# A change to a kernel

A Trainium2 kernel in raw Bass. Each change is traced through the code before it is run; then its result is given, and at the end why.

## The inputs

From the reference program:

~~~python
kernel_name = 'mk_prb_d2_jaxref_r8_2739e7'
~~~

The reference program's inputs, by name, type and shape:

~~~text
L0_attn_hidden_states: float32 [4, 512, 256]
L0_attn_w_qkv: float32 [768, 256]
L0_attn_b_qkv: float32 [768]
L0_attn_w_out: float32 [256, 256]
L0_attn_b_out: float32 [256]
L0_ffn_gate_weight: float32 [16, 256]
L0_ffn_w_gate: float32 [16, 256, 176]
L0_ffn_w_up: float32 [16, 256, 176]
L0_ffn_w_down: float32 [16, 176, 256]
L0_ffn_ws_gate: float32 [256, 352]
L0_ffn_ws_up: float32 [256, 352]
L0_ffn_ws_down: float32 [352, 256]
L1_attn_w_qkv: float32 [384, 256]
L1_attn_b_qkv: float32 [384]
L1_attn_w_out: float32 [256, 256]
L1_attn_b_out: float32 [256]
L1_ffn_W1: float32 [7, 256, 256]
L1_ffn_Wg: float32 [7, 256, 256]
L1_ffn_W2: float32 [7, 256, 256]
L1_ffn_Ws1: float32 [256, 256]
L1_ffn_Wsg: float32 [256, 256]
L1_ffn_Ws2: float32 [256, 256]
L1_ffn_gate_w: float32 [256, 7]
L1_ffn_gate_b: float32 [7]
L1_ffn_biases: float32 [7]
~~~

## The kernel

This version passes the check below. Parts that the changes do not touch are left out, as marked.

~~~python
import concourse.bass as bass
from concourse import mybir
from contextlib import ExitStack
P = 128
B, S, H = 4, 512, 256
T = B * S
TT = T // P
KH = H // P
QT = S // P
E0, TOP0, F0, FS0 = 16, 4, 176, 352
E1, TOP1, F1 = 7, 3, 256
NE, TOP, F = (E0, E1), (TOP0, TOP1), (F0, F1)
# ... lines 13 to 19 stand in the diff
WE0 = WR0 + 2 * 2 * F0 + H
WE1 = KH * 2 * WD
NCH1 = (E1 + 1) * KH
NFS0, NFS1 = 3, F1 // P
NG, R, HD = 8, 4, 8
EPS = 1e-5
AW0 = KH * 3 * H + KH * H + KH * E0
AW1 = KH * (H + 2 * NG * HD) + KH * H + KH * (E1 + 1)
NJ = T // P
CF0 = P + 1 + E0 * E0 + E1 * E1 + R
CF = CF0 + 2 * P + 16 + 80 + NJ + TT + 4 + 1
AWA = AW1 - KH * H
SBUF0 = 16512
BF = 6 + 3 + 2 * E1 + 2 * H
def program(nc, x_in, aw0_in, aw1_in, ws0_in, moe0_in, moe1_in, pad_in, const_in, bias_in, out):
    f32, f32r = mybir.dt.float32, mybir.dt.float32r
    ALU, ACT, AX = mybir.AluOpType, mybir.ActivationFunctionType, mybir.AxisListType
    ctx = ExitStack()
    with ctx:
        i32, u32 = mybir.dt.int32, mybir.dt.uint32
        def place(name, col, shape, dt=f32):
            return nc.alloc_sbuf_tensor_at(name, shape, dt, offset=SBUF0 + 4 * col)
        def sem(name):
            return ctx.enter_context(nc.semaphore(name))
        SM, M = 4096, 6688
        x = place("x", 0, [P, TT, H])
        const = place("const", SM, [P, CF])
        bias = place("bias", SM + 832, [P, BF])
        st = place("st", SM + 1368, [P, TT, 6])
        mv = place("mv", SM + 1464, [P, TT, 2])
        zero = place("zero", SM + 1496, [P, 2])
        rs = place("rs", SM + 1504, [P, 8, TT])
        lg = place("lg", SM + 1632, [P, TT, E0])
        pr = place("pr", SM + 1888, [P, TT, E0])
        slot = [place(f"slot{l}", SM + 2144 + 64 * l, [P, TT * TOP[l]], i32) for l in range(2)]
        wk = [place(f"wk{l}", SM + 2256 + 64 * l, [P, TT * TOP[l]]) for l in range(2)]
        eid = place("eid", SM + 2368, [P, 80], i32)
# ... lines 57 to 69 stand in the diff
        on = place("on", on1, [P, TT, H])
        def areas(l, cols):
            e, k = NE[l], TOP[l]
            shapes = {"r8": [TT, 8], "m8": [TT, 8], "i8": [TT, 8], "fi": [TT, k], "oh": [TT, k, e], "mask": [TT, e],
                      "tmp": [TT, k, e], "scan0": [25, e], "scan1": [25, e], "base": [TT, e], "cmpb": [2 * NPAIR[l] * e]}
            return {n: place(f"{n}_{l}", cols[n], [P] + s, u32 if n == "i8" else f32) for n, s in shapes.items()}
        rt = [areas(0, {"r8": rt0, "m8": rt0 + 128, "i8": rt0 + 256, "fi": rt0 + 384, "oh": rt0 + 448,
                        "mask": rt0 + 1472, "tmp": rt0 + 1728, "scan0": rt0 + 2752, "scan1": rt0 + 3152,
                        "base": rt0 + 3552, "cmpb": rt0 + 3808}),
              areas(1, {"r8": rt1, "m8": rt1 + 128, "i8": rt1 + 256, "fi": rt1 + 384, "oh": rt1 + 432,
                        "mask": rt1 + 768, "tmp": rt1 + 992, "scan0": rt1 + 1328, "scan1": rt1 + 1504,
                        "base": rt1 + 880, "cmpb": rt1})]
        wexp = [place("wexp0", M, [P, E0 * WE0], f32r), place("wexp1", M, [P, E1 * WE1], f32r)]
        ws_raw = place("ws_raw", M, [P, NFS0, WD])
        w_shared = [[place(f"wsh0_{f}", work0 + 2 * WD * f, [P, 2, WD], f32r) for f in range(NFS0)],
                    [place(f"wsh1_{f}", c, [P, 2, WD], f32r) for f, c in enumerate((xt1 + 8192, on1 + 4104))]]
        stage0 = place("stage0", stg0, [P, 3, WR0])
        stage1 = place("stage1", M + 34912, [P, 4, WD])
# ... lines 88 to 97 stand in the diff
        hbl = [place(f"hbl{l}", c + 1024, [P, 2, 2 * KH, P], f32r) for l, (a, c) in enumerate(two)]
        yb = [place(f"yb{l}", c + 2048, [P, 2, 2, H]) for l, (a, c) in enumerate(two)]
        yg = [[place(f"yg{l}_{b}", c, [P, TOP[l], QT, H]) for b, c in enumerate(at)] for l, at in
              enumerate(((xt1, xt1 + 8192, on1, M + 15872), [M + TOP[1] * QT * H * b for b in range(B)]))]
        shared = (work0 + 4608, M + 12288)
        hs_hi = [place(f"hs_hi{l}", c, [P, 4, S], f32r) for l, c in enumerate(shared)]
        hs_lo = [place(f"hs_lo{l}", c + 2048, [P, 4, S], f32r) for l, c in enumerate(shared)]
        sgs = [place(f"sgs{l}", c + 4096, [P, 2, S]) for l, c in enumerate(shared)]
        hhs = [place(f"hhs{l}", c + 5120, [P, 2, S]) for l, c in enumerate(shared)]
        psum = ctx.enter_context(nc.psum_tensor("psum", [P, 8, 512], f32))
        ident = const[:, 0:P]
        low = [const[:, P + 1:P + 1 + E0 * E0], const[:, P + 1 + E0 * E0:CF0 - R]]
        max_rows = const[:, CF0 - R:CF0]
        before, ones = const[:, CF0:CF0 + P], const[:, CF0 + P:CF0 + 2 * P]
        numbers = const[:, CF0 + 2 * P:CF0 + 2 * P + 16]
        blocks = const[:, CF0 + 2 * P + 16:CF0 + 2 * P + 96]
        fills = const[:, CF0 + 2 * P + 96:CF0 + 2 * P + 96 + NJ]
        token = const[:, CF - 5 - TT:CF - 5]
        choice = const[:, CF - 5:CF - 1]
        upper = const[:, CF - 1:CF]
        bq0, bq1 = bias[:, 0:6], bias[:, 6:9]
        gate_b, route_b = bias[:, 9:9 + E1], bias[:, 9 + E1:9 + 2 * E1]
        bo = [bias[:, BF - (2 - i) * H:BF - (1 - i) * H] for i in range(2)]
        def carve(tensor):
            at = [0]
            def take(*shape):
                n = 1
                for s in shape:
                    n *= s
                ap = tensor[:, at[0]:at[0] + n]
                at[0] += n
                if len(shape) == 2:
                    ap = ap.rearrange("p (a b) -> p a b", b=shape[1])
                if len(shape) == 3:
                    ap = ap.rearrange("p (a b c) -> p a b c", b=shape[1], c=shape[2])
                return ap
            return take
        def attention_weights(l, aw, nq, ng):
            take = carve(awr[l])
            a = [take(aw), take(aw)]
            q0, o0 = KH * ng, KH * ng + KH * nq
            return [(w[:, q0:o0].rearrange("p (k n) -> p k n", k=KH),
                     w[:, o0:aw].rearrange("p (k n) -> p k n", k=KH),
                     [w[:, k * ng:k * ng + P] for k in range(KH)]) for w in a], take
        (w0_hi, w0_lo), _ = attention_weights(0, AW0, 3 * H, E0)
        (w1_hi, w1_lo), _ = attention_weights(1, AW1, H + 2 * NG * HD, E1 + 1)
        work_r0, work_f0 = place("work_r0", work0, [P, 12288], f32r), place("work_f0", work0 + 12288, [P, 3088])
        tr, tf = carve(work_r0), carve(work_f0)
        qk_hi, qk_lo = tr(4, S), tr(4, S)
        v_hi, v_lo = tr(QT, H), tr(QT, H)
        p_hi, p_lo = tr(QT, S), tr(QT, S)
        c_hi, c_lo = tr(KH, S), tr(KH, S)
        vt = tf(KH, S)
        prob = tf(QT, S)
        sm = tf(4, QT)
        work_r1, work_f1 = place("work_r1", M, [P, 14336], f32r), place("work_f1", M + 14336, [P, 6192])
        tr, tf = carve(work_r1), carve(work_f1)
        qc, kc = tr(KH, 3, S), tr(3, S)
        qs = [tr(S) for _ in range(2)]
        km = [tr(R, S) for _ in range(4)]
        mz = tr(QT, P)
        qm_both = place("qm", on1 + 4104, [P, 2, S], f32r)
        qm = [qm_both[:, n, :] for n in range(2)]
        kv = tf(S)
        va = tf(QT, NG, 32)
        pt = [tf(R, S) for _ in range(2)]
        ot = tf(S)
        mx = tf(2, QT * R)
        rec = tf(QT * R)
        lt = [place("lt0", rt0 + 5088, [P, B, S]), work_f1[:, 1536:1536 + T].rearrange("p (b t) -> p b t", b=B)]
        s_x, s_c = [sem(f"s_xin{b}") for b in range(B)], sem("s_c")
        s_lt, s_lx, s_zero, s_nm = (sem(n) for n in ("s_lt", "s_lx", "s_zero", "s_nm"))
        s_raw, s_split, s_wh = sem("s_raw"), sem("s_split"), sem("s_wh")
        s_dve, s_xb, s_ve, s_rt = sem("s_dve"), sem("s_xb"), sem("s_ve"), sem("s_rt")
        s_xn, s_xnT, s_xh, s_xl = sem("s_xn"), sem("s_xnT"), sem("s_xh"), sem("s_xl")
        s_lg, s_ex, s_exd, s_lc = sem("s_lg"), sem("s_ex"), sem("s_exd"), sem("s_lc")
        a_pj, a_hi, a_lo, a_vt, a_vx = sem("a_pj"), sem("a_hi"), sem("a_lo"), sem("a_vt"), sem("a_vx")
        a_vh, a_vl, a_sc, a_m, a_n = sem("a_vh"), sem("a_vl"), sem("a_sc"), sem("a_m"), sem("a_n")
        a_e, a_r, a_p, a_pt, a_ph, a_pl = (sem(n) for n in ("a_e", "a_r", "a_p", "a_pt", "a_ph", "a_pl"))
        a_cx, a_ch, a_cl, a_o, a_y = (sem(n) for n in ("a_cx", "a_ch", "a_cl", "a_o", "a_y"))
        f_gu, f_s, f_h, f_hi, f_lo, f_dn, f_y = (sem(n) for n in ("f_gu", "f_s", "f_h", "f_hi", "f_lo", "f_dn", "f_y"))
        s_out = sem("s_out")
        m_mask, m_pre, m_tot, m_slot = (sem(n) for n in ("m_mask", "m_pre", "m_tot", "m_slot"))
        m_init, m_dc, m_scat = sem("m_init"), sem("m_dc"), sem("m_scat")
        m_ws, m_wsh, m_wsl = sem("m_ws"), sem("m_wsh"), sem("m_wsl")
        w_raw, w_hi, w_pool, w_dve = [sem(f"w_raw{i}") for i in range(3)], sem("w_hi"), sem("w_pool"), sem("w_dve")
        m_raw, m_whi, m_wlo, m_ps = [sem(f"m_raw{i}") for i in range(4)], sem("m_whi"), sem("m_wlo"), sem("m_ps")
        m_xb, m_st = ([sem(f"{n}{i}") for i in range(2)] for n in ("m_xb", "m_st"))
        m_ix, m_tx, m_xh, m_xl = (sem(n) for n in ("m_ix", "m_tx", "m_xh", "m_xl"))
        m_u, m_sg, m_h, m_pad = sem("m_u"), sem("m_sg"), sem("m_h"), sem("m_pad")
        m_th, m_hh, m_hl, m_d, m_y = (sem(n) for n in ("m_th", "m_hh", "m_hl", "m_d", "m_y"))
        m_yg, m_fin = [sem(f"m_yg{b}") for b in range(B)], sem("m_fin")
        def pairs(l, n):
            return n + l * NPAIR[0]
        def pairs_by_two(l, step, n):
            return step * (n + l * (NPAIR[0] // 2))
        def tiles(l, n):
            return n + l * B * NFS0
        def batches(l, n):
            return n + l * B
        def layers(l, n):
            return n + l
        def scattered(l, n):
            return n + l * 16 * TT * TOP0
        def choices(l, n):
            return 2 * (n + l * TOP0)
        def sums(l, b):
            return b if l == 0 else B - 1 + b
        b_pj, b_kv, b_hi, b_lo, b_vt, b_va = (sem(n) for n in ("b_pj", "b_kv", "b_hi", "b_lo", "b_vt", "b_va"))
        b_qd, b_kd, b_sn, b_mx = (sem(n) for n in ("b_qd", "b_kd", "b_sn", "b_mx"))
        b_m1, b_m2, b_mt, b_qm, b_st, b_ex = (sem(n) for n in ("b_m1", "b_m2", "b_mt", "b_qm", "b_st", "b_ex"))
# ... lines 209 to 215 stand in the diff
        BY_DVE = (5, 6, 7, 8, 10, 12, 14, 15)
        def low_ready(engine, e):
            if e in BY_DVE:
                engine.wait_ge(w_dve, BY_DVE.index(e) + 1)
            else:
                engine.wait_ge(w_pool, sum(n not in BY_DVE for n in range(e + 1)))
        def chunk(n):
            if n < E1 * KH:
                w = wexp[1][:, n * 2 * WD:(n + 1) * 2 * WD]
                return w[:, 0:WD], w[:, WD:2 * WD]
            return w_shared[1][n - E1 * KH][:, 0, :], w_shared[1][n - E1 * KH][:, 1, :]
        def expert0(e):
            return wexp[0][:, e * WE0:(e + 1) * WE0]
        def xt_bank(layer, b, k):
            return ((0, 2), (3, 0), (6, 7), (4, 5))[b][k] if layer == 1 else 2 * b + k
        PROJECTED = (0, 2, 1, 3, 4, 5)
        def routes(b, s):
            return isinstance(b, int) and b == 0 and s == NG
        def turns(s, following):
            never = QT * R
            return {"maxima": 1, "outputs": 6, "values": 4 if s == NG + 1 else never,
                    "project": 13 if following and NG - 3 <= s < NG else never}
        ring, read = {}, []
        def next_bank(engine, use, reader, value):
            if len(read) >= 3:
                engine.wait_ge(*read[-3])
            ring[use] = psum[:, (len(read) + 1) % 3, :]
            read.append((reader, value))
            return ring[use]
        @block.sync
        def _(sp):
            for b in range(B):
                sp.dma_start(x[:, b * QT:(b + 1) * QT, :],
                             x_in[b * S:(b + 1) * S, :].rearrange("(p t) h -> p t h", t=QT)).then_inc(s_x[b], 16)
            sp.dma_start(const[:], const_in).then_inc(s_c, 16)
            sp.dma_start(bias[:], bias_in).then_inc(s_c, 16)
            sp.dma_start(raw0[:], aw0_in).then_inc(s_raw, 16)
            sp.dma_start(ws_raw[:], ws0_in.rearrange("(f p) c -> p f c", p=P)).then_inc(m_ws, 16)
            sp.wait_ge(s_split, SPLIT_A0)
# ... lines 255 to 261 stand in the diff
                sp.dma_start(stage0[:, e % 3, :], moe0_in[e * P:(e + 1) * P, :]).then_inc(w_raw[e % 3], 16)
            def load_pair(l, j):
                if j >= 2:
                    sp.wait_ge(m_tx, pairs(l, j - 1))
                    sp.wait_ge(m_ix, pairs(l, j - 1))
                sp.dma_start(xb[l][:, j % 2], xg[l][j * 2 * P:(j + 1) * 2 * P, :].rearrange("(n p) h -> p n h", p=P)
                             ).then_inc(m_xb[j % 2], 16)
            def load_results(l, b, k):
                r = k * T + b * S
                sp.dma_start(yg[l][b][:, k], yk[l][r:r + S, :].rearrange("(p t) h -> p t h", t=QT)).then_inc(m_yg[b], 16)
            for e in range(8):
                load_expert(e)
            sp.wait_ge(m_scat, scattered(0, 16 * TT * TOP0))
            load_pair(0, 0)
            load_pair(0, 1)
            for e in range(8, 11):
                load_expert(e)
            more = {3: (11,), 4: (12,), 5: (13, 14), 6: (15,)}
            for j in range(2, NPAIR[0]):
                load_pair(0, j)
                for e in more.get(j, ()):
                    load_expert(e)
                if j == 12:
                    low_ready(sp, 13)
                    low_ready(sp, E0 - 1)
                    sp.dma_start(raw1[0][:], aw1_in[:, 0:AWA]).then_inc(s_raw, 16)
                    sp.dma_start(raw1[1][:], aw1_in[:, AWA:AW1]).then_inc(s_raw, 16)
            sp.wait_ge(s_split, SPLIT_A1)
            for i in range(2):
                sp.wait_ge(m_st[i], pairs_by_two(0, 32, NPAIR[0] // 2))
            for b in range(B):
                load_results(0, b, 0)
                load_results(0, b, 1)
            def stack_keys(u):
                b, g = u // NG, u % NG
                if g == 0:
                    sp.wait_ge(b_lo, 3 * b + (2 if b else 1))
                if u:
                    sp.wait_ge(b_kd, u * R * 16)
                if u < 4:
                    sp.wait_ge(b_km, u + 3)
                else:
                    sp.wait_ge(b_st, 2 * QT * (u - 3))
                for r in range(R):
                    sp.dma_start(km[u % 4][24 * r:24 * r + 24, r, :].bitcast(f32),
                                 kc[g * HD:(g + 1) * HD].bitcast(f32)).then_inc(b_kd, 16)
            def stack_queries(u):
                b, g = u // NG, u % NG
                if g % 4 == 0:
                    sp.wait_ge(b_lo, 3 * b + (3 if g else 1 if b else 2))
                if u:
                    sp.wait_ge(b_qd, u * 16)
                if u >= 2:
                    sp.wait_ge(b_qm, u - 1)
                else:
                    sp.wait_ge(b_km, u + 1)
                sp.dma_start(qs[u % 2][0:24 * R, :].bitcast(f32),
                             qc[g % 4 * 32:g % 4 * 32 + 32, g // 4].bitcast(f32)).then_inc(b_qd, 16)
            for u in range(B * NG):
                stack_keys(u)
                stack_queries(u)
            def load_weights(n):
                if n >= 4:
                    sp.wait_ge(m_wlo, n - 3)
                sp.dma_start(stage1[:, n % 4, :], moe1_in[n * P:(n + 1) * P, :]).then_inc(m_raw[n % 4], 16)
            for n in range(4):
                load_weights(n)
            sp.wait_ge(m_scat, scattered(1, 16 * TT * TOP1))
            sp.wait_ge(b_nt, 2 * B)
            load_pair(1, 0)
            load_pair(1, 1)
            for n in range(4, 12):
                load_weights(n)
            for j in range(2, NPAIR[1]):
                load_pair(1, j)
                for n in (2 * j + 8, 2 * j + 9):
                    if n < NCH1:
                        load_weights(n)
            for i in range(2):
                sp.wait_ge(m_st[i], pairs_by_two(1, 32, len(range(i, NPAIR[1], 2))))
            for b in range(B):
                for k in range(TOP1):
                    load_results(1, b, k)
            for b in range(B):
                sp.wait_ge(f_y, batches(1, b + 1))
                sp.wait_ge(m_fin, b + 1)
                sp.dma_start(out[b * S:(b + 1) * S, :].rearrange("(p t) h -> p t h", t=QT),
                             x[:, b * QT:(b + 1) * QT, :]).then_inc(s_out, 16)
            sp.wait_ge(s_out, 16 * B)
        @block.gpsimd
# ... lines 352 to 358 stand in the diff
                pool.wait_ge(s_ve, layer * B + b + 1)
                nc.gpsimd.tensor_tensor(rs[:, 2, b * QT:(b + 1) * QT], rs[:, 0, b * QT:(b + 1) * QT],
                                        zero[:, 1:2].broadcast_to([P, QT]), ALU.pow).then_inc(s_rt, 1)
            for b in range(B):
                root(0, b)
            def add_bias(layer, t):
                nc.gpsimd.tensor_tensor(x[:, t, :], x[:, t, :], bo[layer], ALU.add).then_inc(s_xb, 1)
            def dispatch(l, n):
                k, t = n // TT, n % TT
                if n == 0:
                    pool.wait_ge(m_slot, layers(l, 1))
                    pool.wait_ge(m_init, 2 * 16)
                    pool.wait_ge(s_xn, (l + 1) * TT)
                if t == 0:
                    if k:
                        pool.wait_ge(m_scat, scattered(l, 16 * TT * k))
                    def column(n):
                        return xn[l][:, :, H + n:H + n + 1].rearrange("p t o -> p (t o)")
                    nc.gpsimd.tensor_tensor(column(0), token, choice[:, k:k + 1].broadcast_to([P, TT]), ALU.add).then_inc(m_dc, 1)
                    high(column(1), wk[l][:].rearrange("p (t k) -> p t k", k=TOP[l])[:, :, k]).then_inc(m_dc, 1)
                    pool.wait_ge(m_dc, choices(l, k + 1))
                at = t * TOP[l] + k
                nc.gpsimd.indirect_dma_start(xg[l], bass.IndirectOffsetOnAxis(ap=slot[l][:, at:at + 1], axis=0),
                                             xn[l][:, t, :], None).then_inc(m_scat, 16)
            def results(l, j):
                pool.wait_ge(m_ix, pairs(l, j + 1))
                pool.wait_ge(m_y, pairs(l, j + 1))
                for i in range(2):
                    nc.gpsimd.indirect_dma_start(yk[l], bass.IndirectOffsetOnAxis(ap=dest[:, j % 8, i:i + 1], axis=0),
                                                 yb[l][:, j % 2, i, :], None).then_inc(m_st[j % 2], 16)
            def low_expert(e):
                w, r = expert0(e), stage0[:, e % 3, :]
                pool.wait_ge(w_hi, e + 1)
                down = slice(WR0 - H, WR0)
                nc.gpsimd.tensor_tensor(w[:, down], r[:, down], w[:, down].bitcast(f32), ALU.subtract)
                nc.gpsimd.tensor_tensor(w[:, WR0:WE0], r[:, 0:WE0 - WR0], w[:, 0:WE0 - WR0].bitcast(f32),
                                        ALU.subtract).then_inc(w_pool, 1)
            def add_results(b):
                pool.wait_ge(m_yg[b], 16 * (TOP0 + TOP1))
                nc.gpsimd.tensor_tensor(yg[1][b][:, 1], yg[1][b][:, 1], yg[1][b][:, 2], ALU.add).then_inc(m_ps, 1)
            for f in range(NFS0):
                pool.wait_ge(m_wsh, f + 1)
                nc.gpsimd.tensor_tensor(w_shared[0][f][:, 1, :], ws_raw[:, f, :], w_shared[0][f][:, 0, :].bitcast(f32),
                                        ALU.subtract).then_inc(m_wsl, 1)
            pool.wait_ge(s_c, 32)
            early = {0: 0, 20: 1, 24: 2, 44: 3, 48: 4}
            for n in range(TT * TOP0):
                if n in early:
                    low_expert(early[n])
                dispatch(0, n)
            low_expert(9)
            more = {0: (11,), 1: (13,)}
            for j in range(NPAIR[0]):
                results(0, j)
                for e in more.get(j, ()):
                    low_expert(e)
                if j == 2:
                    pool.wait_ge(a_y, B + 1)
                if 2 <= j < 2 + TT:
                    add_bias(0, j - 2)
                if j == 18:
                    for i, c in enumerate((slice(0, AWA), slice(AWA, AW1))):
# ... lines 421 to 441 left out
        def _(pe):
# ... lines 443 to 446 left out
            def tokens_t(layer, b):
                pe.wait_ge(s_xn, layer * TT + (b + 1) * QT)
                for k in range(KH):
                    for t in range(QT):
                        ins = nc.tensor.transpose(psum[:, xt_bank(layer, b, k), t * P:(t + 1) * P],
                                                  xn[layer][:, b * QT + t, k * P:(k + 1) * P], ident)
# ... lines 453 to 495 left out
            def pair_t(l, j):
# ... lines 497 to 499 left out
                for i in range(2):
                    for c in range(KH):
                        ins = nc.tensor.transpose(psum[:, 4, (i * KH + c) * P:(i * KH + c + 1) * P],
                                                  xb[l][:, j % 2, i, c * P:(c + 1) * P], ident)
                ins.then_inc(m_tx, 1)
            def pair_up(l, j, off):
# ... lines 506 to 509 left out
                for i in range(2):
                    o = psum[:, 2 * (j % 2) + i, 0:width]
                    for c in range(KH):
                        at = (c * width, WR0 + c * width) if l == 0 else (2 * c * WD, (2 * c + 1) * WD)
                        hi, lo = (wexp[l][:, bass.ds(off[i] + a, width)] for a in at)
                        nc.tensor.matmul(o, xbh[l][:, j % 2, i * KH + c, :], hi, start=c == 0, stop=False)
                        nc.tensor.matmul(o, xbh[l][:, j % 2, i * KH + c, :], lo, start=False, stop=False)
                        ins = nc.tensor.matmul(o, xbl[l][:, j % 2, i * KH + c, :], hi, start=False, stop=c == KH - 1)
# ... lines 518 to 824 left out
        def _(act):
# ... lines 826 to 831 left out
            def normalised(layer, b):
                act.wait_ge(s_nm, layer * B + b + 1)
                for t in range(b * QT, (b + 1) * QT):
                    nc.scalar.activation(xn[layer][:, t, 0:H], x[:, t, :], ACT.Identity, scale=rs[:, 4, t:t + 1],
# ... lines 836 to 853 left out
            def pair_high(l, j):
# ... lines 855 to 857 left out
                copy(xbh[l][:, j % 2].rearrange("p c t -> p (c t)"), psum[:, 4, :]).then_inc(m_xh, 1)
# ... lines 859 to 869 left out
            def pair_out(l, j):
# ... lines 871 to 873 left out
                act.wait_ge(m_ix, pairs(l, j + 1))
                for i in range(2):
                    ins = nc.scalar.activation(yb[l][:, j % 2, i, :], psum[:, 6, i * H:(i + 1) * H], ACT.Identity,
                                               scale=share[:, j % 8, i:i + 1])
# ... lines 878 to 897 left out
            def projections(b1, o0):
                for i, n in enumerate(PROJECTED[:4] if b1 == 0 else range(4)):
# ... lines 900 to 953 left out
            def more_experts(j):
                for e in {1: (8, 9), 2: (10, 11), 3: (12, 13), 4: (14, 15)}.get(j, ()):
                    high_expert(e)
                if j == 20:
                    act.wait_ge(s_raw, 3 * 16)
                    for i, c in enumerate((slice(0, AWA), slice(AWA, AW1))):
# ... lines 960 to 968 left out
            for n in range(2):
                copy(qs[n], zero[:, 0:1].broadcast_to([P, S])).then_inc(b_km, 1)
            for n in range(4):
                copy(km[n], max_rows.unsqueeze(2).broadcast_to([P, R, S])).then_inc(b_km, 1)
# ... lines 973 to 1056 left out
        def _(dve):
# ... lines 1058 to 1088 left out
            def take_logits(layer, ne):
# ... lines 1090 to 1093 left out
                else:
                    v.tensor_tensor(lg[:, :, 0:ne], logits, gate_b.unsqueeze(1).broadcast_to([P, TT, ne]),
# ... lines 1096 to 1106 left out
            def exponents(l):
                e = NE[l]
                then(v.reduce_max(mx1, lg[:, :, 0:e], AX.X))
                v.tensor_tensor(pr[:, :, 0:e], lg[:, :, 0:e], mx1.unsqueeze(2).broadcast_to([P, TT, e]),
                                ALU.subtract).then_inc(s_ex, 1)
            def mask_steps(l):
# ... lines 1113 to 1124 left out
                note(v.tensor_tensor(p, p, mx1.unsqueeze(2).broadcast_to([P, TT, e]), ALU.mult))
                yield
                noted()
                if l == 1:
                    note(v.tensor_tensor(r8[:, :, 0:e], p, route_b.unsqueeze(1).broadcast_to([P, TT, e]), ALU.add))
# ... lines 1130 to 1142 left out
                note(v.tensor_tensor(oh[:].rearrange("p t k e -> p (t k) e"),
                                     fi[:].rearrange("p t k -> p (t k)").unsqueeze(2).broadcast_to([P, TT * k, e]),
                                     numbers[:, 0:e].unsqueeze(1).broadcast_to([P, TT * k, e]), ALU.is_equal))
# ... lines 1146 to 1158 left out
            def slot_steps(l):
# ... lines 1160 to 1165 left out
                for n, d in enumerate((1, 2, 4, 8)):
# ... lines 1167 to 1171 left out
                note(v.tensor_tensor(cb, cnt.unsqueeze(2).broadcast_to([P, e, NJ]),
                                     fills.unsqueeze(1).broadcast_to([P, e, NJ]), ALU.is_gt))
# ... lines 1174 to 1179 left out
                note(v.tensor_tensor(ce, low[l].rearrange("p (a b) -> p a b", b=e),
                                     nblk.unsqueeze(1).broadcast_to([P, e, e]), ALU.mult))
# ... lines 1182 to 1189 left out
                note(v.scalar_tensor_tensor(out=base[:], in0=first_block.unsqueeze(1).broadcast_to([P, TT, e]),
                                            scalar=float(P), in1=base[:], op0=ALU.mult, op1=ALU.add))
                yield
                noted()
                note(v.tensor_tensor(tmp[:], oh[:], base[:].unsqueeze(2).broadcast_to([P, TT, k, e]), ALU.mult))
                yield
                noted()
                note(v.reduce_sum(fi[:], tmp[:], AX.X))
                yield
                noted()
                note(v.tensor_copy(slot[l][:], fi[:].rearrange("p t k -> p (t k)")))
                yield
                note(v.tensor_tensor(tmp[:], oh[:], p.unsqueeze(2).broadcast_to([P, TT, k, e]), ALU.mult))
                yield
                noted()
                weight = wk[l][:].rearrange("p (t k) -> p t k", k=k)
                note(v.reduce_sum(weight, tmp[:], AX.X))
                yield
                noted()
                if l == 1:
                    note(v.reduce_sum(mx1, weight, AX.X))
                    yield
                    noted()
                    note(v.reciprocal(sm1, mx1))
                    yield
                    noted()
                    note(v.tensor_tensor(weight, weight, sm1.unsqueeze(2).broadcast_to([P, TT, k]), ALU.mult))
                    yield
                    noted()
                at = q["cmpb"][0:1, :].rearrange("p (b e) -> p b e", e=e)
                note(v.tensor_tensor(at, blocks[0:1, 0:nb].unsqueeze(2).broadcast_to([1, nb, e]),
                                     first_block[0:1].unsqueeze(1).broadcast_to([1, nb, e]), ALU.is_ge))
                yield
                noted()
                note(v.reduce_sum(small[0:1, 0:nb], at, AX.X))
                yield
                noted()
                v.tensor_scalar(eid[0:1, 0:nb], small[0:1, 0:nb], -1.0, float((WE0, WE1)[l]),
                                ALU.add, ALU.mult).then_inc(m_slot, 1)
                dve.wait_ge(m_slot, layers(l, 1))
                yield
            def shared(l, nf, between):
                def add_shared(k):
                    noted()
                    dve.wait_ge(f_dn, tiles(l, (k + 1) * nf))
                    add_to_tokens(slice(k * QT, (k + 1) * QT), 6).then_inc(f_y, 1)
                for j in range(B * nf):
                    dve.wait_ge(f_s, tiles(l, j + 1))
                    v.tensor_tensor(hhs[l][:, j % 2, :], sgs[l][:, j % 2, :], psum[:, 2 + j % 2, :], ALU.mult).then_inc(f_h, 1)
                    if j % nf == 0 and j:
                        add_shared(j // nf - 1)
                    between(j, 0)
                    dve.wait_ge(f_hi, tiles(l, j + 1))
                    v.tensor_tensor(hs_lo[l][:, j % 4, :], hhs[l][:, j % 2, :], hs_hi[l][:, j % 4, :].bitcast(f32),
                                    ALU.subtract).then_inc(f_lo, 1)
                    between(j, 1)
                add_shared(B - 1)
            def pair_index(l, j):
                dve.wait_ge(m_xb[j % 2], pairs_by_two(l, 16, j // 2 + 1))
# ... lines 1249 to 1255 stand in the diff
                                xbh[l][:, j % 2].rearrange("p c t -> p (c t)").bitcast(f32), ALU.subtract).then_inc(m_xl, 1)
            def pair_hidden(l, j):
                dve.wait_ge(m_sg, pairs(l, j + 1))
                if j >= 1:
                    dve.wait_ge(m_th, pairs(l, j))
                g = psum[:, 2 * (j % 2):2 * (j % 2) + 2, :]
                if l == 0:
                    v.tensor_tensor(hb[0][:, :, 192:192 + F0 - P], sgb[0][:, :, P:F0], g[:, :, F0 + P:2 * F0], ALU.mult)
                v.tensor_tensor(hb[l][:, :, 0:F[l]], sgb[l][:, :, 0:F[l]], g[:, :, F[l]:2 * F[l]], ALU.mult).then_inc(m_h, 1)
            def hidden_low(l, j):
                dve.wait_ge(m_hh, pairs(l, j + 1))
                v.tensor_tensor(hbl[l][:, j % 2].rearrange("p c t -> p (c t)"), psum[:, 5, :],
                                hbh[l][:, j % 2].rearrange("p c t -> p (c t)").bitcast(f32), ALU.subtract).then_inc(m_hl, 1)
            def routed(l, weights):
                pair_index(l, 0)
                pair_low(l, 0)
                for j in range(NPAIR[l] + 1):
                    if j + 1 < NPAIR[l]:
                        pair_index(l, j + 1)
                        pair_low(l, j + 1)
                    if j < NPAIR[l]:
                        pair_hidden(l, j)
                    if j >= 1:
                        hidden_low(l, j - 1)
                    weights(j)
            def combine0(b, bank):
                dve.wait_ge(f_y, batches(0, b + 1))
                dve.wait_ge(s_xb, TT)
                dve.wait_ge(m_yg[b], 16 * TOP0)
                tiles = slice(b * QT, (b + 1) * QT)
                for k in range(1 if b else TOP0):
                    noted()
                    note(v.tensor_tensor(x[:, tiles, :], x[:, tiles, :], yg[0][b][:, k], ALU.add))
                if b:
                    dve.wait_ge(m_ps, sums(0, b))
                    noted()
                    note(add_to_tokens(tiles, bank))
                noted()
            def combine1(b):
                dve.wait_ge(f_y, batches(1, b + 1))
                dve.wait_ge(m_ps, sums(1, b + 1))
                for k in range(2):
                    noted()
                    note(v.tensor_tensor(x[:, b * QT:(b + 1) * QT, :], x[:, b * QT:(b + 1) * QT, :], yg[1][b][:, k], ALU.add))
                    if k == 0:
                        yield
                noted()
            def projections(b1, o0):
                for i, n in enumerate(PROJECTED[:4] if b1 == 0 else range(4)):
                    dve.wait_ge(a_hi, b1 * 4 + i + 1)
                    v.scalar_tensor_tensor(out=qk_lo[:, n, :], in0=psum[:, o0 + n, :], scalar=bq0[:, n:n + 1],
                                           in1=qk_hi[:, n, :].bitcast(f32), op0=ALU.add, op1=ALU.subtract).then_inc(a_lo, 1)
            for b in range(B):
                dve.wait_ge(s_x[b], 16)
                moments(0, b)
                if b >= 1:
                    root(0, b - 1)
            low_parts(0, 0)
            root(0, B - 1)
# ... lines 1315 to 1415 left out
            def normalise(b, g):
                dve.wait_ge(b_ox, b * NG + (g + 1))
                o = (psum[:, 7, :] if b * NG + g == B * NG - 1 else ring["outputs", b * NG + g]).rearrange("p (q c) -> p q c", c=32)
                v.reciprocal(rec[:].unsqueeze(2), o[:, :, HD:HD + 1]).then_inc(b_rc, 1)
                dve.wait_ge(b_rc, b * NG + (g + 1))
                v.tensor_tensor(on[:, bass.ts(b, QT), g * 32:(g + 1) * 32].rearrange("p t (r d) -> p t r d", d=HD),
                                o[:, :, 0:HD].rearrange("p (t r) d -> p t r d", r=R),
                                rec[:].rearrange("p (t r) -> p t r", r=R).unsqueeze(3).broadcast_to([P, QT, R, HD]),
# ... lines 1424 to 1488 left out
                v.tensor_tensor(on_lo[:, k, b * S:(b + 1) * S], psum[:, n, :], on_hi[:, k, b * S:(b + 1) * S].bitcast(f32),
                                ALU.subtract).then_inc(b_nl, 1)
            def low_chunk(n):
                w_high, w_low = chunk(n)
                dve.wait_ge(m_whi, n + 1)
                v.tensor_tensor(w_low, stage1[:, n % 4, :], w_high.bitcast(f32), ALU.subtract).then_inc(m_wlo, 1)
            for b in range(B):
                low_chunk(2 * b)
                low_chunk(2 * b + 1)
                dve.wait_ge(b_o, b + 1)
                add_to_tokens(slice(b * QT, (b + 1) * QT), 2 * b).then_inc(b_y, 1)
            dve.wait_ge(b_y, B)
            low_chunk(8)
            low_chunk(9)
            def more_weights(j):
                for n in (2 * j + 10, 2 * j + 11):
                    if n < NCH1:
                        low_chunk(n)
            routed(1, more_weights)
            dve.wait_ge(s_xb, 2 * TT)
            def all_results():
                for b in range(B):
                    for _ in combine1(b):
                        yield
                    v.memset(rs[:, 7, b:b + 1], 0.0).then_inc(m_fin, 1)
                    yield
            to_tokens = all_results()
            def add_results(j, half):
                if j >= 3 and j % 2:
                    next(to_tokens, None)
            shared(1, NFS1, add_results)
            for _ in to_tokens:
                pass
def kernel(**inputs):
    import numpy as np
    import concourse.bacc as bacc
    from concourse.bass_utils import run_bass_kernel_spmd
    a = {k: np.ascontiguousarray(v) for k, v in inputs.items()}
    zeros = lambda *s: np.zeros(s, np.float32)
    def halves(w):
        return w.reshape(KH, P, -1).transpose(1, 0, 2).reshape(P, -1)
    def columns(vec):
        return vec.reshape(-1, P).T
    aw0 = np.concatenate([halves(a["L0_ffn_gate_weight"].T), halves(a["L0_attn_w_qkv"].T),
                          halves(a["L0_attn_w_out"].T)], 1)
    gate1 = np.concatenate([a["L1_ffn_gate_w"], zeros(H, 1)], 1)
    aw1 = np.concatenate([halves(gate1), halves(a["L1_attn_w_qkv"].T), halves(a["L1_attn_w_out"].T)], 1)
    def shared(gate, up, down):
        n = gate.shape[1]
        pad = -n % P
        gate, up = (np.concatenate([w, zeros(H, pad)], 1) for w in (gate, up))
        down = np.concatenate([down, zeros(pad, H)], 0)
        return np.concatenate([np.concatenate([halves(gate[:, f:f + P]), halves(up[:, f:f + P]), down[f:f + P]], 1)
                               for f in range(0, n + pad, P)], 0)
    ws0 = shared(a["L0_ffn_ws_gate"], a["L0_ffn_ws_up"], a["L0_ffn_ws_down"])
    moe0 = zeros(E0, P, WR0)
    gate_up = np.concatenate([a["L0_ffn_w_gate"], a["L0_ffn_w_up"]], 2)
    for c in range(KH):
        moe0[:, :, c * 2 * F0:(c + 1) * 2 * F0] = gate_up[:, c * P:(c + 1) * P, :]
    moe0[:, :, WR0 - 2 * H:WR0 - H] = a["L0_ffn_w_down"][:, 0:P, :]
# ... lines 1549 to 1555 stand in the diff
    shared1 = shared(a["L1_ffn_Ws1"], a["L1_ffn_Wsg"], a["L1_ffn_Ws2"])
    moe1 = np.concatenate([experts1, shared1], 0)
    const = zeros(P, CF)
    const[:, 0:P] = np.eye(P, dtype=np.float32)
    for r in range(R):
        const[26 * R - 2 * (R - r):26 * R - 2 * (R - r) + 2, CF0 - R + r] = 1.0
    const[:, CF0:CF0 + P] = np.triu(np.ones((P, P), np.float32), 1)
    const[:, CF0 + P:CF0 + 2 * P] = 1.0
    const[:, CF0 + 2 * P:CF0 + 2 * P + 16] = np.arange(16)
    const[:, CF0 + 2 * P + 16:CF0 + 2 * P + 96] = np.arange(80)
    const[:, CF0 + 2 * P + 96:CF0 + 2 * P + 96 + NJ] = np.arange(NJ) * P
    const[:, CF0 + 2 * P + 96] = -1.0
    const[:, CF - 5 - TT:CF - 5] = np.arange(TT) // QT * S + np.arange(P)[:, None] * QT + np.arange(TT) % QT
    const[:, CF - 5:CF - 1] = np.arange(4) * T
    const[64:P, CF - 1] = 1.0
    for e in range(E0):
        const[:, P + 1 + e * E0:P + 1 + e * E0 + e] = 1.0
    for e in range(E1):
        const[:, P + 1 + E0 * E0 + e * E1:P + 1 + E0 * E0 + e * E1 + e] = 1.0
    bias = np.concatenate([columns(a["L0_attn_b_qkv"]), columns(a["L1_attn_b_qkv"]),
                           np.broadcast_to(a["L1_ffn_gate_b"], (P, E1)),
                           np.broadcast_to(a["L1_ffn_biases"], (P, E1)),
                           np.broadcast_to(a["L0_attn_b_out"], (P, H)),
                           np.broadcast_to(a["L1_attn_b_out"], (P, H))], 1)
    host = {"x": a["L0_attn_hidden_states"].reshape(T, H), "aw0": aw0, "aw1": aw1,
            "ws0": ws0, "moe0": moe0, "moe1": moe1, "pad": pad, "const": const, "bias": bias}
    nc = bacc.Bacc("TRN2", target_bir_lowering=False, num_devices=1)
    arrays, args = {}, []
    for name, value in host.items():
        arrays[f"in_{name}"] = np.ascontiguousarray(value)
        args.append(nc.dram_tensor(f"in_{name}", value.shape, mybir.dt.float32, kind="ExternalInput").ap())
    args.append(nc.dram_tensor("out_0", (T, H), mybir.dt.float32, kind="ExternalOutput").ap())
    program(nc, *args)
    r = run_bass_kernel_spmd(nc, [arrays], core_ids=[0])
    return r.results[0]["out_0"].reshape(B, S, H)
~~~

## The check

Each version is built for the chip and then run in the instruction-level simulator with its race detector on. The run must end, and the outputs must be finite and agree with the reference within bounds. A version can fail by a data race, a semaphore race, a deadlock, NaN or inf, wrong values, a read of memory that it has not written, or a refusal by the build. The simulator fills memory that was never written with NaN and refuses most reads of bytes that still belong to an earlier tile.

## Change 1, to the kernel above

~~~diff
--- before.py
+++ after.py
@@ -13,7 +13,7 @@
 NPAIR = tuple(-(-(T * k // P + e - 1) // 2) for e, k in zip(NE, TOP))
 PAD = 4 * P
 ROWS = tuple(-(-2 * n * P // PAD) * PAD for n in NPAIR)
-HX = H + 2
+HX = (H + 16, H + 2)
 WD = 2 * KH * P + H
 WC = 2 * KH * P
 WR0 = 2 * 2 * F0 + 2 * H
@@ -57,13 +57,13 @@
         dest = place("dest", SM + 2448, [P, 8, 2], i32)
         share = place("share", SM + 2464, [P, 8, 2])
         small = place("small", SM + 2480, [P, 80])
-        rt0, xt0, aw0, work0 = M + 2304, M + 10880, M + 19072, M + 23232
-        stg0, xn0 = M + 38608, M + 42256
+        rt0, xt0, aw0, work0 = M + 2176, M + 10752, M + 18944, M + 23104
+        stg0, xn0 = M + 38480, M + 42128
         xn1, xt1, aw1, on1 = M + 20528, M + 24656, M + 37984, M + 40576
         rt1 = on1 + 2048
         xt_hi = [place(f"xt_hi{l}", c, [P, KH, T], f32r) for l, c in enumerate((xt0, xt1))]
         xt_lo = [place(f"xt_lo{l}", c + 4096, [P, KH, T], f32r) for l, c in enumerate((xt0, xt1))]
-        xn = [place(f"xn{l}", c, [P, TT, HX]) for l, c in enumerate((xn0, xn1))]
+        xn = [place(f"xn{l}", c, [P, TT, HX[l]]) for l, c in enumerate((xn0, xn1))]
         awr = [place("aw0", aw0, [P, 2 * AW0], f32r), place("aw1", aw1, [P, 2 * AW1], f32r)]
         raw0 = place("raw0", stg0, [P, AW0])
         raw1 = [place("raw1_a", M + 40576, [P, AWA]), place("raw1_b", M + 40576 + AWA, [P, AW1 - AWA])]
@@ -88,10 +88,10 @@
         on_hi = place("on_hi", xt1 - 8192, [P, KH, T], f32r)
         on_lo = place("on_lo", xt1 - 4096, [P, KH, T], f32r)
         two = ((xn0, M + WE0 * E0), (on1, M + 21504))
-        hidden = (xn0 + 3080, on1 + 3080)
-        xb = [place(f"xb{l}", a, [P, 2, 2, HX]) for l, (a, c) in enumerate(two)]
-        xbh = [place(f"xbh{l}", a + 1032, [P, 2, 2 * KH, P], f32r) for l, (a, c) in enumerate(two)]
-        xbl = [place(f"xbl{l}", a + 2056, [P, 2, 2 * KH, P], f32r) for l, (a, c) in enumerate(two)]
+        hidden = (xn0 + 4 * HX[0] + 2048, on1 + 4 * HX[1] + 2048)
+        xb = [place(f"xb{l}", a, [P, 2, 2, HX[l]]) for l, (a, c) in enumerate(two)]
+        xbh = [place(f"xbh{l}", a + 4 * HX[l], [P, 2, 2 * KH, P], f32r) for l, (a, c) in enumerate(two)]
+        xbl = [place(f"xbl{l}", a + 4 * HX[l] + 1024, [P, 2, 2 * KH, P], f32r) for l, (a, c) in enumerate(two)]
         sgb = [place(f"sgb{l}", a, [P, 2, F1]) for l, a in enumerate(hidden)]
         hb = [place(f"hb{l}", a + 512, [P, 2, F1]) for l, a in enumerate(hidden)]
         hbh = [place(f"hbh{l}", c, [P, 2, 2 * KH, P], f32r) for l, (a, c) in enumerate(two)]
@@ -209,7 +209,7 @@
         b_km = sem("b_km")
         b_pv, b_ot, b_ox, b_rc, b_on, b_nt = (sem(n) for n in ("b_pv", "b_ot", "b_ox", "b_rc", "b_on", "b_nt"))
         b_nh, b_nl, b_o, b_y = (sem(n) for n in ("b_nh", "b_nl", "b_o", "b_y"))
-        xg = [nc.dram_tensor(f"xg{l}", (ROWS[l], HX), f32, kind="Internal").ap() for l in range(2)]
+        xg = [nc.dram_tensor(f"xg{l}", (ROWS[l], HX[l]), f32, kind="Internal").ap() for l in range(2)]
         yk = [nc.dram_tensor(f"yk{l}", (TOP[l] * T + PAD, H), f32, kind="Internal").ap() for l in range(2)]
         block = ctx.enter_context(nc.Block())
         SPLIT_A0, SPLIT_A1 = 1, 3
@@ -255,7 +255,7 @@
             for l in range(2):
                 n = ROWS[l] // PAD
                 sp.dma_start(xg[l].rearrange("(n p) h -> n p h", p=PAD),
-                             pad_in[l * PAD:(l + 1) * PAD, :].unsqueeze(0).broadcast_to([n, PAD, HX])).then_inc(m_init, 16)
+                             pad_in[l * PAD:(l + 1) * PAD, 0:HX[l]].unsqueeze(0).broadcast_to([n, PAD, HX[l]])).then_inc(m_init, 16)
             def load_expert(e):
                 if e >= 3:
                     low_ready(sp, e - 3)
@@ -352,7 +352,8 @@
         def _(pool):
             nc.gpsimd.memset(zero[:, 0:1], 0.0).then_inc(s_zero, 1)
             nc.gpsimd.memset(zero[:, 1:2], -0.5).then_inc(s_zero, 1)
-            pool.wait_ge(s_zero, 2)
+            nc.gpsimd.memset(xn[0][:, :, H + 2:HX[0]], 0.0).then_inc(s_zero, 1)
+            pool.wait_ge(s_zero, 3)
             def high(o, i):
                 return nc.gpsimd.tensor_tensor(o, i, zero[:, 0:1].broadcast_to([P, i.shape[1]]), ALU.add)
             def root(layer, b):
@@ -1249,7 +1250,7 @@
                 if j >= 8:
                     dve.wait_ge(m_st[j % 2], pairs_by_two(l, 32, j // 2 - 3))
                 v.tensor_copy(dest[:, j % 8, :], xb[l][:, j % 2, :, H:H + 1].rearrange("p n o -> p (n o)"))
-                v.tensor_copy(share[:, j % 8, :], xb[l][:, j % 2, :, H + 1:HX].rearrange("p n o -> p (n o)")).then_inc(m_ix, 1)
+                v.tensor_copy(share[:, j % 8, :], xb[l][:, j % 2, :, H + 1:H + 2].rearrange("p n o -> p (n o)")).then_inc(m_ix, 1)
             def pair_low(l, j):
                 dve.wait_ge(m_xh, pairs(l, j + 1))
                 v.tensor_tensor(xbl[l][:, j % 2].rearrange("p c t -> p (c t)"), psum[:, 4, :],
@@ -1549,7 +1550,7 @@
     for r in (0, 64):
         moe0[:, r:r + F0 - P, WR0 - H:WR0] = a["L0_ffn_w_down"][:, P:F0, :]
     moe0 = moe0.reshape(E0 * P, WR0)
-    pad = zeros(2 * PAD, HX)
+    pad = zeros(2 * PAD, HX[0])
     for l in range(2):
         pad[l * PAD:(l + 1) * PAD, H] = TOP[l] * T + np.arange(PAD)
     experts1 = np.concatenate([a["L1_ffn_W1"], a["L1_ffn_Wg"], a["L1_ffn_W2"]], 2).reshape(E1 * KH * P, WD)
~~~

### Trace

1. Hunks in order.
   - `HX` becomes a pair: 272 for layer 0 and 258 for layer 1.
   - `rt0, xt0, aw0, work0, stg0, xn0` all move down by 128 columns. `xn[l]` takes `HX[l]`.
   - `xb/xbh/xbl/hidden` offsets become `4 * HX[l]` and onward.
   - `xg[l]` rows take `HX[l]`.
   - The pad DMA reads `0:HX[l]` of a 272-wide `pad`.
   - Pool gains `memset(xn[0][:, :, H + 2:HX[0]])`, which increments `s_zero`. Its wait becomes 3.
   - `share` reads `H + 1:H + 2`.
   - The host `pad` is 272 wide.

2. Space. `xn0` = 6688 + 42128 = 48816 and holds 16*272 = 4352 columns, so it ends at 53168. In bytes that is 16512 + 4*53168 = 229184. The Trainium skill's SBUF page gives 224 KiB active, 229376 bytes, so 192 bytes remain. `SBUF0` = 16512 already leaves 16 KiB below it. Layer 1's highest printed areas do not move: `wsh1_1` ends at M+44680+1536 = M+46216, column 52904. The space fits.

3. Layer 0 pair buffers, relative to `xn0`: `xb` 0..1088 (2*2*272), `xbh` 1088..2112, `xbl` 2112..3136, `sgb` from 3136 (4*272+2048) to 3648, `hb` to 4160. They are adjacent without overlap and end at M+46288. Layer 1 gives 1032, 2056 and 3080, the old constants. `xb0` lies over `xn0`, and `load_pair(0, 0)` follows `sp.wait_ge(m_scat, scattered(0, 16 * TT * TOP0))`, the count of all 64 scatters. At that value the sources have been read.

4. The moved chain, relative to M.
   - `rt0` is 2176. Its `cmpb` begins at 5984 with 2*40*16 = 1280 columns, and `lt0` covers 7264..9312.
   - `xt0` covers 10752..18944.
   - `aw0` is 18944 + 2*2080 = 23104, which is `work0`.
   - `work0` + 12288 + 3088 = 38480, which is `stg0`. `stage0` has 3*1216 = 3648 columns and ends at 42128, which is `xn0`.
   
   There is no overlap inside the chain. Two objects that did not move are `ws_raw` at 0..2304 (3*768) and `wexp0` at 0..34816, with `WE0` = 2176 per expert.

5. Does `rt0` now damage `ws_raw`? `r8_0` has 16*8 = 128 columns, 2176..2304, on top of the last 128 of `ws_raw[:, 2]`. `m8_0` starts at 2304, exactly at its end. The only printed write to `r8` stands under `if l == 1:` and writes `r8[:, :, 0:e]`. For layer 0 `e` is 16, which eight columns cannot hold. So `r8_0` shows no use, and the overlap costs nothing on the printed lines. The rest of `mask_steps` is left out.

6. `rt0` against the experts. Expert 0 ends at 2176, where `rt0` starts, so it still misses all routing data. Experts 1 to 4 (2176, 4352, 6528, 8704) lay over the `rt0` area before. The split of named areas is unchanged in kind: `tmp` 3904..4928 crosses 4352 as 4032..5056 did, `cmpb` 5984..7264 crosses 6528, and `lt0` crosses 8704. No printed routing area meets an expert it did not meet before.

7. `xt0` against the experts. Expert 4 covers 8704..10880. The old `xt0` began at 10880, so expert 4 was clear of it. Now 10752..10880 is shared. In `xt_hi0` ([KH, T]) that is k = 0, columns 0..127, all in batch 0. In expert 4 those are columns 2048..2176, inside `w[:, WR0:WE0]` (1216..2176). The writer is Pool's second `tensor_tensor` in `low_expert(4)`. The ACT high part's body is left out, but the layout puts high values in 0..1216.

8. Can that write meet a pending batch 0 read? Pool issues `low_expert(4)` at n = 48, from `early = {0: 0, 20: 1, 24: 2, 44: 3, 48: 4}`. Before it stand `m_slot` at n = 0, and `m_scat` 256 and 512 at n = 16 and 32. It also waits for `w_hi` 5. `load_expert(4)` needs `low_ready(sp, 1)`, hence Pool's n = 20. So ACT's fifth high expert comes after routing has finished, and logits of every token are done with `xt0`.

9. The other PE readers of `xt_hi0` for batch 0 are the shared FFN's first three tiles and the layer 0 projections. `w_shared[0]` occupies `work0`..+4608 and `qk_hi` starts at `work0`, so the shared weights and the attention buffers take turns. Pool forms the shared low weights before any dispatch, which fits shared first, attention after. The projections of batch 0 are then the last reads. If ACT's high of expert 4 follows its wait for the batch 0 projections, `w_hi` carries that order to Pool. ACT's position for `high_expert(4)` and PE's projection loop are left out, so this edge cannot be closed line by line. The exposed columns belong to the batch whose `xt` dies first.

10. `aw0` 18944..23104 meets experts 8 (17408), 9 and 10 (21760..23936), as 19072..23232 did. `work0` starts inside expert 10 in both layouts. `hbh0` at 34816..35840 meets `c_lo` (34368..35392) and `vt` (35392..36416), as before. `yb0` ends at 37888, below `stg0`. These meetings are no new pairs of owners.

11. `stage0` against `raw1` and `aw1`. The slots are 38480, 39696 and 40912; `raw1` is 40576..41872, over slots 1 and 2. `aw1`, 37984..40576, meets slots 0 and 1. The SP waits at j = 12 are `low_ready(sp, 13)` and `low_ready(sp, E0 - 1)`. The second is `w_dve` 8, covering 14 and 15. All three final users (15, 13, 14) are done. `raw1` stays below `xn0` at 42128.

12. Padding columns. The scatter now reads `xn[0][:, t, :]`, 272 wide. ACT writes 0:H, `column(0)` and `column(1)` write 256 and 257, and the new memset writes 258..271. Pool itself passes `pool.wait_ge(s_zero, 3)` before any scatter, so the bytes have landed. That region is not a target of any printed early load: `raw0` ends at 38480 + 2080 = 40560. An fp32 memset on GpSimd into SBUF is legal.

13. `s_zero` now reaches 3. Could another engine waiting for 2 be satisfied by the wrong pair? The memsets are on one Pool stream. Each core works through them in order, and an instruction completes only when all eight cores are done, per the Trainium skill's GPSIMD page. So the third cannot complete before the second, and two increments still mean both constants. Parts of the other engines are left out, but 2 keeps its meaning.

14. DRAM. `xg0` has 10240 rows of 272, and the pad DMA writes 20 blocks of 512 full rows, while `m_init` 32 precedes the scatters. Layer 1 takes `0:258` of the same `pad`, in matching shapes. `load_pair` moves [P, 2, 272] to the same shape. `dest` reads column 256 and `share` reads 257. Pad rows hold `TOP[l] * T + arange` at H and zero at 257.

15. Weighing. Space, shapes, initialised bytes and semaphore counts close. The riskiest new access is Pool's write of expert 4's last 128 columns over `xt_hi0`, guarded by `pool.wait_ge(w_hi, e + 1)` at n = 48. Its remaining link to the batch 0 reads is in unprinted lines, and a race there is the only real alternative. The exact abutment at 2304 and 2176 and the early-dying tokens support the forecast that the version runs clean.

Verdict before the run: it passes the check (chance of passing: 81 in 100).

### Result

The version passed the check. It also gave the right result on a Trainium2 chip.

## Why change 1 passed

A near version read memory that it had not written, or went out of bounds:

~~~text
RuntimeError: Attempt to read data for sbuf tensor xn0_70 (id: 27) accessed memory that's partially uninitialized
~~~

From that version to this one:

~~~diff
--- before.py
+++ after.py
@@ -353,5 +353,6 @@
             nc.gpsimd.memset(zero[:, 0:1], 0.0).then_inc(s_zero, 1)
             nc.gpsimd.memset(zero[:, 1:2], -0.5).then_inc(s_zero, 1)
-            pool.wait_ge(s_zero, 2)
+            nc.gpsimd.memset(xn[0][:, :, H + 2:HX[0]], 0.0).then_inc(s_zero, 1)
+            pool.wait_ge(s_zero, 3)
             def high(o, i):
                 return nc.gpsimd.tensor_tensor(o, i, zero[:, 0:1].broadcast_to([P, i.shape[1]]), ALU.add)
~~~

The easiest place to break is the widened row. With `HX = (H + 16, H + 2)`, `dispatch` scatters `xn[l][:, t, :]`, which for layer 0 is 272 columns. The printed writers of that row cover less: the ACT `activation` writes `0:H`, `column(0)` writes column 256 and `column(1)` writes 257. Columns 258 to 271 have no other printed writer. The line that fills them is `nc.gpsimd.memset(xn[0][:, :, H + 2:HX[0]], 0.0).then_inc(s_zero, 1)`, and `pool.wait_ge(s_zero, 3)` puts its completion before everything later on Pool, the scatters included.

The near version lacks exactly that memset and waits for 2. Its message names `xn0_70` as "partially uninitialized", which fits rows whose first 258 columns are written and whose last 14 are not. The message names no instruction; the reader is likely the first layer 0 `indirect_dma_start`. The deciding rule, that the simulator refuses most reads of unwritten bytes, this one included, comes from the message and the stated check.

Layer 1 keeps 258 columns, all written, so it needs no fill. The pad rows of `xg0` come from the host's 272-wide `zeros(2 * PAD, HX[0])`. The extra columns carry no value onward: `dest` reads column 256 and `share` reads `H + 1:H + 2`.

The trace in hindsight. The forecast was right. Step 12 decided it: it counted the writers of a 272-wide row and closed columns 258 to 271 with the memset and the wait. Step 15 ranked another place as riskiest, expert 4's low part over `xt_hi0`; the near version's failure lay in the padding. Step 6 holds: expert 0 ends at 2176, where `r8_0` begins, and its offsets recount correctly. Steps 5, 7, 8, 9 and 13 rest partly on left-out lines: any layer 0 use of `r8`, ACT's high part, the projection reads and any waits of other engines on `s_zero`. The pass settles the doubt of step 9 for the simulator's schedule and race detector; one right chip result does not prove that order.

To carry over. When a tile row is widened for padding and a DMA moves the whole row, list the writer of every added column and the wait that puts it before the first DMA read, even if no later instruction uses those values.
